# A change to a kernel

A Trainium2 kernel in Tile for eight cores. Each change is traced through the code before it is run; then its result is given, and at the end why.

## The inputs

From the reference program:

~~~python
kernel_name = 'mk_adaln_d1_jaxref_r4_e1c3d7'
~~~

The reference program's inputs, by name, type and shape, before any split over the cores:

~~~text
L0_attn_X: bfloat16 [4, 1024, 512]
L0_attn_Wq: bfloat16 [512, 512]
L0_attn_bq: bfloat16 [512]
L0_attn_Wk: bfloat16 [512, 512]
L0_attn_bk: bfloat16 [512]
L0_attn_Wv: bfloat16 [512, 512]
L0_attn_bv: bfloat16 [512]
L0_attn_Wo: bfloat16 [512, 512]
L0_attn_bo: bfloat16 [512]
L0_ffn_gate_w: bfloat16 [512, 64]
L0_ffn_bias: bfloat16 [64]
L0_ffn_w_gate: bfloat16 [64, 512, 192]
L0_ffn_w_up: bfloat16 [64, 512, 192]
L0_ffn_w_down: bfloat16 [64, 192, 512]
L0_ffn_ws_gate: bfloat16 [512, 192]
L0_ffn_ws_up: bfloat16 [512, 192]
L0_ffn_ws_down: bfloat16 [192, 512]
L0_c: bfloat16 [4, 512]
L0_wmod: bfloat16 [512, 3072]
~~~

## The kernel

This version passes the check below.

~~~python
import numpy as np
import ml_dtypes
from concourse import mybir, bass
F32 = mybir.dt.float32
BF = mybir.dt.bfloat16
F16 = mybir.dt.float16
I32 = mybir.dt.int32
U32 = mybir.dt.uint32
ACT = mybir.ActivationFunctionType
OP = mybir.AluOpType
AX = mybir.AxisListType
GRP = [list(range(8))]
ALL8 = ("core_a", "core_b", "hbm")
def input_shard_spec():
    return {
        "L0_attn_X": (("core_a", "core_b"), None, None),
        "L0_attn_Wq": ("hbm", None),
        "L0_attn_Wk": ("hbm", None),
        "L0_attn_Wv": ("hbm", None),
        "L0_attn_bq": ("hbm",),
        "L0_attn_bk": ("hbm",),
        "L0_attn_bv": ("hbm",),
        "L0_wmod": (None, ALL8),
        "L0_ffn_w_gate": (ALL8, None, None),
        "L0_ffn_w_up": (ALL8, None, None),
        "L0_ffn_w_down": (ALL8, None, None),
    }
from concourse.libnrt import CoreAddress, get_dma_mask_from_physical, logical_to_physical_core_id
def exchange(tc, out, in_, rearrange=None, repeat=None):
    with tc.collective(replica_groups=GRP, shared_outs=[out], sems=1) as cc:
        (recv,) = cc.sems
        n = cc.remote_dma_broadcast_einops(out, in_, remote_sem=recv, rearrange=rearrange, repeat=repeat)
        cc.wait_inc(recv, n, acquire=[out])
def kernel(tc, ins, outs):
    nc = tc.nc
    g = {k.replace("L0_attn_", "").replace("L0_ffn_", "").replace("L0_", ""): v for k, v in ins.items()}
    out = outs[0]
    bfnp = ml_dtypes.bfloat16
    pid = nc.vector.partition_id()
    sp_pid = nc.sync.partition_id()
    my_b = pid >> 1
    def const(pool, name, arr, dt, eng=None):
        npdt = {F32: np.float32, BF: bfnp, F16: np.float16}[dt]
        t = nc.inline_tensor(np.ascontiguousarray(arr.astype(npdt)), name="c_" + name)
        s = pool.tile(list(arr.shape), dt, name=name)
        (eng or nc.sync).dma_start(s[:], t[:])
        return s
    import contextlib
    import itertools
    with contextlib.ExitStack() as st:
        keep = st.enter_context(tc.sbuf_pool(name="keep", bufs=1))
        ps = st.enter_context(tc.psum_pool(name="ps", bufs=2))
        dram = st.enter_context(tc.tile_pool(name="dram", bufs=1, space=bass.MemoryType.DRAM))
        def psm():
            return ps.tile([128, 512], F32, name="sm", bufs=3)
        modb = keep.tile([128, 4, 2048], F32, name="modb")
        x_all = keep.tile([128, 8, 512], BF, name="x_all")
        WoT = keep.tile([128, 4, 512], BF, name="WoT")
        o_all = [keep.tile([128, 8, 128], F16, name=f"o_all{h}") for h in range(2)]
        s1 = contextlib.ExitStack()
        p1 = s1.enter_context(tc.sbuf_pool(name="ph1", bufs=1))
        s0 = contextlib.ExitStack()
        p0 = s0.enter_context(tc.sbuf_pool(name="ph0", bufs=1, side="right"))
        w2 = s0.enter_context(tc.sbuf_pool(name="w2", bufs=2, side="right"))
        mh = keep.tile([128, 8], F32, name="mh")
        nc.vector.memset(mh[:], -0.5)
        wz = p0.tile([128, 512], BF, name="wz")
        nc.vector.memset(wz[:], 0.0)
        dmy2 = p0.tile([128, 8], F32, name="dmy2")
        nc.scalar.activation(dmy2[:], mh[:], ACT.Exp)
        c_sb = p0.tile([4, 512], BF, name="c_sb")
        nc.sync.dma_start(c_sb[:], g["c"][:, :])
        qi = np.arange(128)
        NEG = -1e30
        cst = np.concatenate([np.eye(128), np.where(qi[None, :] > qi[:, None], NEG, 0.0), np.where(qi[:, None] > qi[None, :], NEG, 0.0)], axis=1)
        cb3 = const(keep, "cb3", cst, BF)
        ib, mS, mT = cb3[:, 0:128], cb3[:, 128:256], cb3[:, 256:384]
        x_sb = p0.tile([128, 8, 512], BF, name="x_sb")
        xr = g["X"][0].rearrange("(t p) d -> p t d", p=128)
        nc.sync.dma_start(x_sb[:, 0:2], xr[:, 0:2])
        wm = p0.tile([128, 4, 384], BF, name="wm")
        nc.sync.dma_start(wm[:], g["wmod"][:, :].rearrange("(k p) n -> p k n", p=128))
        for q in range(1, 4):
            nc.sync.dma_start(x_sb[:, 2 * q:2 * q + 2], xr[:, 2 * q:2 * q + 2])
        w_sb = {}
        for nm in ("Wk", "Wq", "Wv"):
            w_sb[nm] = p0.tile([128, 2, 512], BF, name=nm + "s")
            nc.sync.dma_start(w_sb[nm][:], g[nm][:, :].rearrange("(o p) d -> p o d", p=128))
        bqk = p0.tile([128, 2, 2], BF, name="bqk")
        with nc.allow_non_contiguous_dma(reason="bias columns"):
            nc.sync.dma_start(bqk[:, 0, :], g["bq"][:].rearrange("(o p) -> p o", p=128))
            nc.sync.dma_start(bqk[:, 1, :], g["bk"][:].rearrange("(o p) -> p o", p=128))
        if_ = keep.tile([128, 128], F32, name="if_")
        ih = keep.tile([128, 128], F16, name="ih")
        nc.gpsimd.tensor_copy(if_[:], ib)
        nc.gpsimd.tensor_copy(ih[:], ib)
        dmy = p0.tile([128, 8], F32, name="dmy")
        nc.gpsimd.memset(dmy[:], 1.0)
        nc.gpsimd.tensor_tensor(dmy[:], dmy[:], mh[:], OP.pow)
        warm = ps.tile([128, 512], F32, name="tr", bufs=1)
        for i in range(14):
            nc.tensor.matmul(warm[:], wz[:, 0:128], wz[:], start=True, stop=True)
        hp = contextlib.ExitStack()
        hp.enter_context(tc.high_priority())
        pt = ps.tile([128, 4, 4], BF, name="sm", bufs=3)
        for i in range(4):
            nc.tensor.transpose(pt[:, i, :], c_sb[:, i * 128:i * 128 + 128], ib[0:4, 0:4])
        cT = p0.tile([128, 16], F32, name="cT")
        nc.vector.tensor_copy(cT[:], pt[:].rearrange("p k b -> p (k b)"))
        e0 = p0.tile([128, 16], F32, name="e0")
        nc.scalar.activation(e0[:], cT[:], ACT.Exp, scale=-1.0)
        nc.vector.tensor_scalar(e0[:], e0[:], 1.0, None, op0=OP.add)
        nc.vector.reciprocal(e0[:], e0[:])
        nc.vector.tensor_tensor(e0[:], e0[:], cT[:], OP.mult)
        sT = p0.tile([128, 2, 16], BF, name="sT")
        nc.vector.tensor_copy(sT[:, 0], e0[:])
        nc.vector.tensor_tensor(sT[:, 1], e0[:], sT[:, 0], OP.subtract)
        pm = psm()
        for j in range(3):
            for i in range(8):
                nc.tensor.matmul(pm[:, j * 4:j * 4 + 4], wm[:, i % 4, j * 128:j * 128 + 128], sT[:, i // 4, (i % 4) * 4:(i % 4) * 4 + 4],
                                 start=i == 0, stop=i == 7, skip_group_check=True)
        mod_mine = p0.tile([128, 12], F32, name="mod_mine")
        nc.vector.tensor_copy(mod_mine[:], pm[:, 0:12])
        modT = p0.tile([128, 8, 12], F32, name="modT")
        exchange(tc, modT[:], mod_mine[:], repeat="R p f -> S p R f")
        mv = modT[:].rearrange("p r f -> p (r f)").rearrange("p (c b) -> p c b", b=4)
        sc1 = p0.tile([128, 8, 5], F32, name="sc1")
        nc.vector.memset(sc1[:], 0.0)
        nc.vector.tensor_copy(sc1[:, :, 0:4], mv[:, 0:8, :])
        scb = p0.tile([128, 8, 1], F32, name="scb")
        nc.vector.tensor_copy(scb[:], sc1[:, :, bass.ds(my_b, 1)])
        nc.vector.tensor_scalar(scb[:, 4:8, :], scb[:, 4:8, :], 1.0, None, op0=OP.add)
        sah = p0.tile([128, 4, 2], BF, name="sah")
        nc.vector.tensor_copy(sah[:, :, 0:1], scb[:, 0:4, :])
        nc.vector.tensor_tensor(sah[:, :, 1:2], scb[:, 0:4, :], sah[:, :, 0:1], OP.subtract)
        mf = keep.tile([128, 4, 4, 4], F32, name="mf")
        t0 = p0.tile([128, 4, 4], F32, name="t0")
        for j, sec in ((0, 2), (3, 5)):
            src = mv[:, sec * 4:sec * 4 + 4, :].rearrange("p k b -> p b k")
            nc.vector.tensor_scalar(t0[:], src, 0.0, 2.0, op0=OP.is_ge, op1=OP.mult)
            nc.vector.tensor_scalar(t0[:], t0[:], -1.0, None, op0=OP.add)
            nc.vector.tensor_tensor(mf[:, j], src, t0[:], OP.mult)
            nc.vector.scalar_tensor_tensor(mf[:, j], mf[:, j], 0.25, t0[:], OP.max, OP.mult)
        nc.vector.tensor_copy(mf[:, 1], mv[:, 12:16, :].rearrange("p k b -> p b k"))
        nc.vector.tensor_scalar(mf[:, 2], mv[:, 16:20, :].rearrange("p k b -> p b k"), 1.0, None, op0=OP.add)
        pf = ps.tile([128, 512], F32, name="tr", bufs=1)
        nc.tensor.transpose(pf[0:64, 0:128], mf[:].rearrange("p s b k -> p (s b k)"), if_[:])
        mfT = p0.tile([64, 128], F32, name="mfT")
        nc.vector.tensor_copy(mfT[:], pf[0:64, 0:128])
        moddram = dram.tile([4, 4, 512], F32, name="moddram")
        nc.sync.dma_start(moddram[:].rearrange("s b f -> (s b f)").rearrange("(r f) -> r f", f=128), mfT[:])
        for j in range(4):
            nc.sync.dma_start(modb[:, :, j * 512:j * 512 + 512], moddram[j:j + 1, :, :].to_broadcast([128, 4, 512]))
        hp.close()
        for i in range(8):
            nc.tensor.matmul(warm[:], x_sb[:, 4, 0:128], x_sb[:, 5, :], start=True, stop=True)
        for i in range(10):
            nc.tensor.matmul(warm[:], x_sb[:, 6, 0:128], x_sb[:, 7, :], start=True, stop=True)
        exchange(tc, x_all[:], x_sb[:], rearrange="R p S f -> S p R f")
        wT = {}
        for nm in ("Wk", "Wq", "Wv"):
            wt = p0.tile([128, 4, 256], BF, name=nm + "T")
            pt = ps.tile([128, 4, 256], BF, name="sm", bufs=3)
            for k in range(4):
                for o in range(2):
                    nc.tensor.transpose(pt[:, k, o * 128:o * 128 + 128], w_sb[nm][:, o, k * 128:k * 128 + 128], ib)
            nc.scalar.copy(wt[:], pt[:])
            wT[nm] = wt
        st6 = p0.tile([128, 8, 6], F32, name="st6")
        mvr = p0.tile([128, 8, 2], F32, name="mvr")
        rstd = p0.tile([128, 8], F32, name="rstd")
        nmr = p0.tile([128, 8], F32, name="nmr")
        hhi = [p0.tile([128, 4, 512], F16, name=f"hhi{n}") for n in range(2)]
        hlo = [p0.tile([128, 4, 512], F16, name=f"hlo{n}") for n in range(2)]
        xn = [p0.tile([128, 512], F32, name="xn", bufs=8) for t in range(8)]
        for n in range(2):
            for t in range(4 * n, 4 * n + 4):
                nc.vector.bn_stats(st6[:, t, :], x_sb[:, t, :])
                nc.vector.bn_aggr(mvr[:, t, :], st6[:, t, :])
            ts = slice(4 * n, 4 * n + 4)
            nc.vector.tensor_scalar(rstd[:, ts], mvr[:, ts, 1], 1e-5, None, op0=OP.add)
            nc.gpsimd.tensor_tensor(rstd[:, ts], rstd[:, ts], mh[:, ts], OP.pow)
            nc.vector.scalar_tensor_tensor(nmr[:, ts], mvr[:, ts, 0], -1.0, rstd[:, ts], OP.mult, OP.mult)
            for t in range(4 * n, 4 * n + 4):
                if t % 2:
                    nc.vector.tensor_scalar(xn[t][:], x_sb[:, t, :], rstd[:, t:t + 1], nmr[:, t:t + 1], op0=OP.mult, op1=OP.add)
                else:
                    nc.scalar.activation(xn[t][:], x_sb[:, t, :], ACT.Identity, scale=rstd[:, t:t + 1], bias=nmr[:, t:t + 1])
            for k in range(4):
                if k % 2 == 0:
                    ptw = ps.tile([128, 2, 512], F32, name="big", bufs=2)
                pt = ptw[:, k % 2, :]
                for t in range(4):
                    nc.tensor.transpose(pt[:, t * 128:t * 128 + 128], xn[4 * n + t][:, k * 128:k * 128 + 128], if_[:])
                nc.scalar.activation(hhi[n][:, k, :], pt, ACT.Identity, scale=scb[:, 4 + k, :])
                nc.vector.scalar_tensor_tensor(hlo[n][:, k, :], pt, scb[:, 4 + k, :], hhi[n][:, k, :], OP.mult, OP.subtract)
        sc = float(32.0 ** -0.25)
        pb = psm()
        for qk, nm in ((0, "Wq"), (1, "Wk")):
            for o in range(2):
                for k in range(4):
                    nc.tensor.matmul(pb[:, (qk * 2 + o) * 2:(qk * 2 + o) * 2 + 2], wT[nm][:, k, o * 128:o * 128 + 128], sah[:, k, :], start=k == 0, stop=k == 3, skip_group_check=True)
        bqs = p0.tile([128, 2, 2], F32, name="bqs")
        nc.vector.tensor_reduce(bqs[:].rearrange("p a b -> p (a b)"), pb[:, 0:8].rearrange("p (a b) -> p a b", b=2), axis=AX.X, op=OP.add)
        nc.vector.tensor_tensor(bqs[:], bqs[:], bqk[:], OP.add)
        nc.vector.tensor_scalar(bqs[:], bqs[:], sc, None, op0=OP.mult)
        sar = p0.tile([128, 4, 2, 128], BF, name="sar")
        for k in range(4):
            nc.gpsimd.tensor_copy(sar[:, k], sah[:, k, :].unsqueeze(2).to_broadcast([128, 2, 128]))
        o_mine = [p1.tile([128, 8, 128], F16, name=f"o_mine{h}") for h in range(2)]
        QS = [p1.tile([128, 4, 1024], F16, name=f"QS{o}") for o in range(2)]
        KS = [p1.tile([128, 4, 1024], F16, name=f"KS{o}") for o in range(2)]
        qn = [p1.tile([128, 1024], F16, name=f"qn{o}") for o in range(2)]
        kn = [p1.tile([128, 1024], F16, name=f"kn{o}") for o in range(2)]
        V = p1.tile([128, 8, 8, 33], F16, name="V")
        ql = [p0.tile([128, 1024], F16, name=f"ql{i}") for i in range(4)]
        one_d = nc.inline_tensor(np.concatenate([np.ones((1, 4096), np.float16), np.zeros((63, 4096), np.float16)]), name="c_one")
        def proj(o, qk, n):
            nm, nat = (("Wq", qn), ("Wk", kn))[qk]
            pq = psm()
            for i in range(8):
                src = hhi[n] if i < 4 else hlo[n]
                nc.tensor.matmul(pq[:], wT[nm][:, i % 4, o * 128:o * 128 + 128], src[:, i % 4, :], start=i == 0, stop=i == 7)
            sl_ = slice(n * 512, n * 512 + 512)
            nc.scalar.activation(nat[o][:, sl_], pq[:], ACT.Identity, scale=sc, bias=bqs[:, qk, o:o + 1])
            q32 = w2.tile([128, 512], F32, name="q32")
            nc.scalar.activation(q32[:], pq[:], ACT.Identity, scale=sc, bias=bqs[:, qk, o:o + 1])
            nc.gpsimd.tensor_tensor(ql[o * 2 + qk][:, sl_], q32[:], nat[o][:, sl_], OP.subtract)
        def stack(o, qk):
            S, nat = ((QS, qn), (KS, kn))[qk]
            lo = ql[o * 2 + qk]
            dh = dram.tile([128, 1024], F16, name=f"dh{o}{qk}")
            dl = dram.tile([128, 1024], F16, name=f"dl{o}{qk}")
            nc.sync.dma_start(dh[:], nat[o][:])
            nc.sync.dma_start(dl[:], lo[:])
            for j, src in enumerate((dh, dl, dh) if qk == 0 else (dh, dh, dl)):
                nc.sync.dma_start(S[o][j * 32:j * 32 + 32, :, :], src[:].rearrange("(h p) f -> p h f", h=4))
        proj(0, 1, 0)
        proj(0, 0, 0)
        nc.gpsimd.memset(V[:, :, :, 32:33], 1.0)
        patx = contextlib.ExitStack()
        pa_ = patx.enter_context(tc.sbuf_pool(name="pat", bufs=2))
        CHB = [[(0, 512, 512)], [(1, 512, 512)], [(2, 512, 512)], [(3, 512, 512)], [(4, 512, 512)], [(5, 640, 384), (7, 896, 128)]]
        CHA = [[(0, 0, 512)], [(1, 128, 384), (3, 384, 128)], [(2, 256, 256), (6, 768, 256)]]
        def row_max(p, order):
            o, pr = p // 2, p % 2
            for qh in order:
                full = o in stacked
                mx = pa_.tile([128, 2, 4, 2], F32, name=f"mxt{qh}")
                for i in range(4 * qh, 4 * qh + 4):
                    W = 128 * (i + 1)
                    for c0 in range(0, W, 512):
                        w = min(512, W - c0)
                        pp = ps.tile([128, 2, 512], F32, name="big", bufs=2)
                        for h in range(2):
                            r0 = 64 * pr + 32 * h
                            if full:
                                lhs, rhs = QS[o][:, 2 * pr + h, i * 128:i * 128 + 128], KS[o][:, 2 * pr + h, c0:c0 + w]
                            else:
                                lhs, rhs = qn[o][r0:r0 + 32, i * 128:i * 128 + 128], kn[o][r0:r0 + 32, c0:c0 + w]
                            nc.tensor.matmul(pp[:, h, 0:w], lhs, rhs, start=True, stop=True, skip_group_check=True)
                        if c0 + w == W:
                            for h in range(2):
                                nc.tensor.matmul(pp[:, h, w - 128:w], ib, mS, start=False, stop=True, skip_group_check=True)
                        nc.vector.tensor_reduce(mx[:, :, i % 4, c0 // 512], pp[:, :, 0:w], axis=AX.X, op=OP.max)
                        yield 0.07 + 2 * w / 960, mx[0:1, 0, i % 4, c0 // 512:c0 // 512 + 1]
                mneg = pa_.tile([128, 8], F32, name="mneg")
                if qh == 0:
                    nc.vector.tensor_scalar(mneg[:], mx[:].rearrange("p h i c -> p (h i) c")[:, :, 0], -1.0, None, op0=OP.mult)
                else:
                    nc.vector.tensor_reduce(mneg[:], mx[:].rearrange("p h i c -> p (h i) c"), axis=AX.X, op=OP.max, negate=True)
                pp = ps.tile([8, 128], F32, name="tr", bufs=1)
                nc.tensor.transpose(pp[0:8, 0:128], mneg[:], if_[:])
                mr = pa_.tile([8, 128], F16, name="mr")
                nc.scalar.copy(mr[:], pp[0:8, 0:128])
                for h in range(2):
                    nc.scalar.dma_start(QS[o][96:97, 2 * pr + h, qh * 512:qh * 512 + 512], mr[4 * h:4 * h + 4, :])
        stacked = set()
        def soft(p):
            o, pr = p // 2, p % 2
            PTs = [pa_.tile([128, 9, 512], F16, name="PT", bufs=3) for _ in range(2)]
            loc = {}
            def chunk(hh, gi, grp):
                hd = 2 * pr + hh
                pp = psm()
                c0 = 0
                for j, q0, w in grp:
                    nc.tensor.matmul(pp[:, c0:c0 + w], KS[o][:, hd, j * 128:j * 128 + 128], QS[o][:, hd, q0:q0 + w],
                                     start=c0 == 0, stop=True, skip_group_check=True)
                    if q0 == j * 128:
                        nc.tensor.matmul(pp[:, c0:c0 + 128], ib, mT, start=False, stop=True, skip_group_check=True)
                    for q in range(q0, q0 + w, 128):
                        loc[(j, q // 128)] = (gi, c0 + q - q0)
                    c0 += w
                nc.scalar.activation(PTs[hh][:, gi, :], pp[:], ACT.Exp)
            for hh in range(2):
                for gi, grp in enumerate(CHB):
                    chunk(hh, gi, grp)
                    yield 0.3
            for hh in range(2):
                for gi, grp in enumerate(CHA):
                    chunk(hh, 6 + gi, grp)
                    yield 0.3
            for hh in range(2):
                po = psm()
                for i in range(8):
                    for j in range(i + 1):
                        gi, c0 = loc[(j, i)]
                        nc.tensor.matmul(po[:, i * 33:i * 33 + 33], PTs[hh][:, gi, c0:c0 + 128], V[:, j, p * 2 + hh, :], start=j == 0, stop=j == i, skip_group_check=True)
                    if i % 2:
                        yield (0.1, 0.2, 0.35, 0.45)[i // 2]
                ou = pa_.tile([128, 8, 33], F32, name="ou")
                nc.scalar.copy(ou[:].rearrange("p i d -> p (i d)"), po[:, 0:264])
                rc = pa_.tile([128, 8, 1], F32, name="rc")
                nc.vector.reciprocal(rc[:], ou[:, :, 32:33])
                c0 = pr * 64 + hh * 32
                nc.gpsimd.tensor_tensor(o_mine[o][:, :, c0:c0 + 32], ou[:, :, 0:32], rc[:].to_broadcast([128, 8, 32]), OP.mult)
        loads = []
        def gated(src):
            if loads:
                dst, el, dr = loads.pop(0)
                nc.gpsimd.tensor_copy(el, src)
                nc.gpsimd.dma_start(dst, dr)
        steps = [0]
        def weave(main, fill, alpha):
            budget = 0.0
            for d, src in main:
                steps[0] += 1
                if steps[0] > 26:
                    gated(src)
                budget += d * alpha
                while budget > 0.0:
                    c = next(fill, None)
                    if c is None:
                        return
                    budget -= c
        def vproj():
            pbv = psm()
            for i in range(8):
                nc.tensor.matmul(pbv[:, 0:256], sar[:, i % 4, i // 4, :], wT["Wv"][:, i % 4, :], start=i == 0, stop=i == 7)
            bv2 = p0.tile([128, 256], F32, name="bv2")
            nc.vector.tensor_tensor(bv2[:], pbv[:, 0:256], bv_b[:], OP.add)
            yield 1.0
            for t in range(8):
                pv = psm()
                for k in range(4):
                    nc.tensor.matmul(pv[:, 0:256], hhi[t // 4][:, k, (t % 4) * 128:(t % 4) * 128 + 128], wT["Wv"][:, k, :], start=k == 0, stop=k == 3)
                v32 = w2.tile([128, 256], F32, name="v32")
                nc.scalar.copy(v32[:], pv[:, 0:256])
                nc.gpsimd.tensor_tensor(V[:, t, :, 0:32], v32[:].rearrange("p (h d) -> p h d", h=8),
                                        bv2[:].rearrange("p (h d) -> p h d", h=8), OP.add)
                yield 0.53
        def fill0():
            proj(0, 1, 1)
            yield 0.1
            proj(0, 0, 1)
            yield 3.6
            stack(0, 1)
            stack(0, 0)
            stacked.add(0)
            yield from vproj()
            for n in range(2):
                for qk in (1, 0):
                    proj(1, qk, n)
                    yield 2.1
            stack(1, 1)
            stack(1, 0)
            stacked.add(1)
        def maxes():
            for p in range(4):
                yield from row_max(p, (0, 1) if p == 0 else (1, 0))
        for o in range(2):
            nc.sync.dma_start(KS[o][96:128, :, :], one_d[0:32, :])
            nc.sync.dma_start(QS[o][96:128, :, :], one_d[32:64, :])
        bv_b = p0.tile([128, 256], BF, name="bv_b")
        nc.sync.dma_start(bv_b[:], g["bv"][:].unsqueeze(0).to_broadcast([128, 256]))
        main = maxes()
        weave(main, fill0(), 0.8)
        s0.close()
        pw = st.enter_context(tc.sbuf_pool(name="pw", bufs=1, side="right"))
        wg = pw.tile([128, 8, 4, 192], BF, name="wg")
        wu = pw.tile([128, 8, 4, 192], BF, name="wu")
        wd = pw.tile([96, 8, 2, 512], BF, name="wd")
        sg = pw.tile([128, 4, 192], BF, name="sg")
        su = pw.tile([128, 4, 192], BF, name="su")
        sd = pw.tile([96, 2, 512], BF, name="sd")
        for t, nm in ((wg, "w_gate"), (wu, "w_up")):
            for e in range(8):
                loads.append((t[:, e], t[0:1, e, 0, 0:1], g[nm][e, :, :].rearrange("(p k) f -> p k f", p=128)))
        loads.append((sg[:], sg[0:1, 0, 0:1], g["ws_gate"][:, :].rearrange("(k p) f -> p k f", p=128)))
        loads.append((su[:], su[0:1, 0, 0:1], g["ws_up"][:, :].rearrange("(k p) f -> p k f", p=128)))
        loads.append((sd[:], sd[0:1, 0, 0:1], g["ws_down"][:, :].rearrange("(k p) f -> p k f", p=96)))
        for e in range(8):
            loads.append((wd[:, e], wd[0:1, e, 0, 0:1], g["w_down"][e, :, :].rearrange("(k p) f -> p k f", p=96)))
        ar = np.arange
        rst = np.ones((8, 32)); rst[:, 0] = 0.0
        kbase = 6146.0 - 96.0 * ar(8)[:, None] - 768.0 * ar(8)[None, :]
        ae_e, ae_a = ar(96) % 8, ar(96) // 8
        pad = lambda m: np.concatenate([m, np.zeros((32, m.shape[1]))], axis=0)
        dm_e = pad((ae_e[:, None] == np.tile(ar(8), 8)[None, :]) * 1.0)
        dm_a = pad((ae_a[:, None] == np.repeat(ar(12), 8)[None, :]) * 1.0)
        cf = const(pw, "cf", np.concatenate([np.tile(rst.reshape(1, 256), (128, 1)),
                                             np.tile(kbase.reshape(1, 64), (128, 1)), dm_e, dm_a], axis=1), F32)
        rsts, kbs, dme, dma_ = cf[:, 0:256], cf[:, 256:320], cf[0:96, 320:384], cf[0:96, 384:480]
        cbt = const(pw, "cbt", np.concatenate([np.where(qi[:, None] < qi[None, :], 0.0, -1.0), np.ones((128, 128))], axis=1), BF)
        tri, ones = cbt[:, 0:128], cbt[:, 128:256]
        rowid = np.repeat(ar(32)[None, :] * 128 + qi[:, None] - 2048.0, 8, axis=1)
        eind = pad((ae_e[:, None] == ar(8)[None, :]) * 1.0)
        ch = const(pw, "ch", np.concatenate([rowid, eind], axis=1), F16)
        rowc, eindc = ch[:, 0:256], ch[0:96, 256:264]
        gw = keep.tile([128, 4, 64], BF, name="gw")
        bo_b = keep.tile([128, 512], BF, name="bo_b")
        eb_b = keep.tile([128, 64], BF, name="eb_b")
        pat2 = patx.enter_context(tc.sbuf_pool(name="pat2", bufs=1))
        wo_sb = pat2.tile([128, 4, 512], BF, name="wo_sb")
        nc.sync.dma_start(wo_sb[:], g["Wo"][:, :].rearrange("(o p) d -> p o d", p=128))
        nc.sync.dma_start(gw[:], g["gate_w"][:, :].rearrange("(k p) n -> p k n", p=128))
        gwf = keep.tile([128, 4, 64], F32, name="gwf")
        nc.gpsimd.tensor_copy(gwf[:], gw[:])
        ones32 = pat2.tile([128, 128], F32, name="ones32")
        nc.gpsimd.memset(ones32[:], 1.0)
        gp = pat2.tile([128, 4, 4, 64], F32, name="gp")
        gs = pat2.tile([128, 512], F32, name="gs")
        Gh = pw.tile([128, 4, 4, 64], F16, name="Gh")
        Gl = pw.tile([128, 4, 4, 64], F16, name="Gl")
        lgc = pw.tile([128, 2, 4, 64], F32, name="lgc")
        for i, sec in ((1, 1), (0, 2)):
            for b in range(4):
                nc.gpsimd.tensor_tensor(gp[:, :, b], gwf[:], mf[:, sec, b, :].unsqueeze(2).to_broadcast([128, 4, 64]), OP.mult)
            nc.vector.tensor_reduce(gs[:, i * 256:i * 256 + 256], gp[:].rearrange("p k b e -> p (b e) k"), axis=AX.X, op=OP.add)
        nc.gpsimd.tensor_copy(Gh[:], gp[:])
        nc.gpsimd.tensor_tensor(Gl[:], gp[:], Gh[:], OP.subtract)
        def prep_router():
            pc = ps.tile([128, 512], F32, name="tr", bufs=1)
            nc.tensor.matmul(pc[:], ones32[:], gs[:], start=True, stop=True)
            nc.vector.tensor_copy(lgc[:].rearrange("p i b e -> p (i b e)"), pc[:])
            yield 1.0
        def zipped(main, side, skip, every):
            for i, v in enumerate(main):
                yield v
                if i >= skip and i % every == 0:
                    w = next(side, None)
                    if w is not None:
                        yield w
            yield from side
        nc.sync.dma_start(bo_b[:], g["bo"][:].unsqueeze(0).to_broadcast([128, 512]))
        nc.sync.dma_start(eb_b[:], g["bias"][:].unsqueeze(0).to_broadcast([128, 64]))
        xg = pw.tile([128, 4, 512], F32, name="xg")
        pas = []
        def half_wo():
            for b in range(4):
                if b % 2 == 0:
                    pas.append(ps.tile([128, 2, 512], F32, name="big", bufs=2))
                pt = ps.tile([128, 2, 128], F16, name="sm", bufs=3)
                for k in range(2):
                    nc.tensor.transpose(pt[:, k, :], o_all[0][:, 2 * b + k, :], ih[:])
                oT = pw.tile([128, 2, 128], F16, name=f"oTa{b}")
                nc.vector.tensor_copy(oT[:], pt[:])
                for k in range(2):
                    nc.tensor.matmul(pas[b // 2][:, b % 2, :], oT[:, k, :], WoT[:, 2 * k, :], start=k == 0, stop=False, skip_group_check=True)
                yield 1.0
        def prep_wot():
            for kk in range(2):
                pt = ps.tile([128, 2, 512], BF, name="sm", bufs=3)
                for k in range(2):
                    for o in range(4):
                        nc.tensor.transpose(pt[:, k, o * 128:o * 128 + 128], wo_sb[:, o, (kk * 2 + k) * 128:(kk * 2 + k) * 128 + 128], ib)
                nc.scalar.copy(WoT[:, kk * 2:kk * 2 + 2, :], pt[:])
                yield 0.6
        def fill1():
            yield from soft(0)
            yield from soft(1)
            exchange(tc, o_all[0][:], o_mine[0][:], rearrange="R p S f -> S p R f")
            yield from prep_wot()
            for b in range(4):
                nc.gpsimd.tensor_tensor(xg[:, b, :], bo_b[:], modb[:, b, 0:512], OP.mult)
                nc.gpsimd.tensor_tensor(xg[:, b, :], xg[:, b, :], x_all[:, 2 * b, :], OP.add)
            yield from soft(2)
            yield from zipped(soft(3), itertools.chain(half_wo(), prep_router()), 2, 2)
        fill = fill1()
        weave(main, fill, 0.8)
        while loads:
            dst, el, dr = loads.pop(0)
            nc.gpsimd.dma_start(dst, dr)
        for _ in fill:
            pass
        exchange(tc, o_all[1][:], o_mine[1][:], rearrange="R p S f -> S p R f")
        patx.close()
        s1.close()
        p2 = st.enter_context(tc.sbuf_pool(name="ph2", bufs=1, reuse_waits="tile"))
        v2 = st.enter_context(tc.sbuf_pool(name="v2", bufs=2, reuse_waits="tile"))
        Gts = [p2.tile([128, 6, 512], BF, name=f"Gt{i}") for i in range(3)]
        dmy3 = p2.tile([128, 8], F32, name="dmy3")
        nc.scalar.activation(dmy3[:], mh[:], ACT.Sigmoid)
        x1 = xg
        h2T = p2.tile([128, 4, 4, 128], F16, name="h2T")
        sum1 = p2.tile([128, 4], F32, name="sum1")
        ssq = p2.tile([128, 4], F32, name="ssq")
        nmn = p2.tile([128, 4], F32, name="nmn")
        rs2 = p2.tile([128, 4], F32, name="rs2")
        nm2 = p2.tile([128, 4], F32, name="nm2")
        h2d = dram.tile([4, 8, 128, 512], F16, name="h2d")
        cum = p2.tile([128, 256], F32, name="cum")
        lgp = ps.tile([128, 256], F32, name="tr", bufs=1)
        A = {}
        lgf = sb_ = p2.tile([128, 4, 64], F32, name="sb_")
        bas = tmp = p2.tile([128, 4, 64], F32, name="tmp")
        def s1(b):
            pt = ps.tile([128, 2, 128], F16, name="sm", bufs=3)
            for k in range(2):
                nc.tensor.transpose(pt[:, k, :], o_all[1][:, 2 * b + k, :], ih[:])
            A["oT", b] = oT = v2.tile([128, 2, 128], F16, name="oT")
            (nc.vector.tensor_copy if b % 2 else nc.scalar.copy)(oT[:], pt[:])
        def sM(b):
            A["pa", b] = pa = pas[b // 2][:, b % 2, :]
            for k in range(2):
                nc.tensor.matmul(pa, A["oT", b][:, k, :], WoT[:, 2 * k + 1, :], start=False, stop=k == 1, skip_group_check=True)
        def sA(b):
            A["xn", b] = t1 = v2.tile([128, 512], F32, name="x2n", bufs=4)
            nc.vector.tensor_tensor(t1[:], A["pa", b], modb[:, b, 0:512], OP.mult)
            c = slice(b, b + 1)
            nc.vector.scalar_tensor_tensor(x1[:, b, :], t1[:], 1.0, xg[:, b, :], OP.mult, OP.add, accum_out=sum1[:, c])
            nc.vector.tensor_scalar(nmn[:, c], sum1[:, c], -1.0 / 512.0, None, op0=OP.mult)
            nc.scalar.activation(t1[:], x1[:, b, :], ACT.Square, bias=nmn[:, c], accum_out=ssq[:, c])
        def sB(b):
            c = slice(b, b + 1)
            nc.vector.tensor_scalar(rs2[:, c], ssq[:, c], 1.0 / 512.0, 1e-5, op0=OP.mult, op1=OP.add)
            nc.gpsimd.tensor_tensor(rs2[:, c], rs2[:, c], mh[:, c], OP.pow)
            nc.gpsimd.tensor_tensor(nm2[:, c], nmn[:, c], rs2[:, c], OP.mult)
        def sT(b):
            A["pt", b] = pt = ps.tile([128, 512], F32, name="sm", bufs=3)
            for k in range(4):
                nc.tensor.transpose(pt[:, k * 128:k * 128 + 128], x1[:, b, k * 128:k * 128 + 128], if_[:])
            A["hi", b] = hi = v2.tile([128, 512], F16, name="xb", bufs=4)
            nc.scalar.copy(hi[:], pt[:])
        def sL(b):
            A["lo", b] = lo = v2.tile([128, 512], F16, name="xb", bufs=4)
            nc.vector.tensor_tensor(lo[:], A["pt", b][:], A["hi", b][:], OP.subtract)
        def sG(b, part):
            for k in range(4):
                w = A[part, b][:, k * 128:k * 128 + 128]
                for q, G in enumerate((Gh, Gl) if part == "hi" else (Gh,)):
                    nc.tensor.matmul(lgp[:, b * 64:b * 64 + 64], w, G[:, k, b, :], start=part == "hi" and k == 0 and q == 0, stop=part == "lo" and k == 3, skip_group_check=True)
        def sX(b):
            nc.scalar.activation(A["xn", b][:], x1[:, b, :], ACT.Identity, scale=rs2[:, b:b + 1], bias=nm2[:, b:b + 1])
        def sF(b):
            nc.vector.scalar_tensor_tensor(bas[:, b, :], lgc[:, 0, b, :], nm2[:, b:b + 1], lgc[:, 1, b, :], OP.mult, OP.add)
            nc.vector.scalar_tensor_tensor(lgf[:, b, :], lgp[:, b * 64:b * 64 + 64], rs2[:, b:b + 1], bas[:, b, :], OP.mult, OP.add)
        def sm(b):
            hm = A["xn", b]
            nc.gpsimd.tensor_tensor(hm[:], hm[:], modb[:, b, 1024:1536], OP.mult)
        def sh(b):
            A["h2", b] = h2 = v2.tile([128, 512], F16, name="h2", bufs=4)
            nc.gpsimd.tensor_tensor(h2[:], A["xn", b][:], modb[:, b, 512:1024], OP.add)
        def s5(b):
            share(b, h2d[b], A["h2", b][:], repeat="R p f -> S R p f")
        def share(i, dst, src, **kw):
            n = cc.remote_dma_broadcast_einops(dst, src, remote_sem=cc.sems[i], **kw)
            cc.wait_inc(cc.sems[i], n, acquire=[dst])
        oall3 = v2.tile([128, 8, 512], BF, name="oall", bufs=1)
        nc.gpsimd.memset(oall3[:], 0.0)
        sa_ = p2.tile([96, 2, 512], BF, name="sa_")
        pgs = {}
        def h2_t(b):
            pt = ps.tile([128, 4, 128], F16, name="sm", bufs=3)
            for k in range(4):
                nc.tensor.transpose(pt[:, k, :], A["h2", b][:, k * 128:k * 128 + 128], ih[:])
            nc.scalar.copy(h2T[:, :, b, :], pt[:])
        def shared(f, u, half):
            if f not in pgs:
                pgs[f] = ps.tile([128, 1024], F32, name="big", bufs=2)
            w, c = (sg, su)[u], u * 512 + half * 256
            for k in range(4):
                nc.tensor.matmul(pgs[f][0:96, c:c + 256], w[:, k, f * 96:f * 96 + 96], h2T[:, k, 2 * half:2 * half + 2].rearrange("p b t -> p (b t)"),
                                 start=k == 0, stop=k == 3, skip_group_check=True)
        sgm = p2.tile([128, 4, 64], F32, name="sgm")
        selR = p2.tile([128, 8, 8, 4], BF, name="selR")
        codeR = p2.tile([128, 8, 8, 4], F32, name="codeR")
        Yd = dram.tile([8, 8, 96, 512], BF, name="Yd")
        selv_r, code_r = selR[:].rearrange("p c e b -> p c (e b)"), codeR[:].rearrange("p c e b -> p c (e b)")
        second = contextlib.ExitStack()
        cc = second.enter_context(tc.collective(replica_groups=GRP, shared_outs=[h2d[b] for b in range(4)] + [selv_r, code_r] + [Yd[q] for q in range(8)], sems=14))
        order = tc.manual_schedule(engines={mybir.EngineType.PE, mybir.EngineType.DVE, mybir.EngineType.Activation, mybir.EngineType.Pool})
        order.__enter__()
        s1(0)
        s1(1)
        s1(2)
        sM(0)
        sM(1)
        s1(3)
        sM(2)
        sA(0)
        sT(0)
        sM(3)
        sA(1)
        sB(0)
        sT(1)
        sG(0, "hi")
        sL(0)
        sX(0)
        sA(2)
        sB(1)
        sG(0, "lo")
        sT(2)
        sG(1, "hi")
        sL(1)
        sm(0)
        sX(1)
        sA(3)
        sB(2)
        sG(1, "lo")
        sT(3)
        sG(2, "hi")
        sL(2)
        sh(0)
        s5(0)
        sF(0)
        sB(3)
        sG(2, "lo")
        sG(3, "hi")
        sL(3)
        sG(3, "lo")
        sm(1)
        sh(1)
        s5(1)
        sF(1)
        sF(2)
        sX(2)
        sF(3)
        nc.scalar.activation(sgm[:], lgf[:], ACT.Sigmoid)
        sX(3)
        sm(2)
        sh(2)
        nc.vector.tensor_tensor(sb_[:], sgm[:], eb_b[:].unsqueeze(1).to_broadcast([128, 4, 64]), OP.add)
        gsv = sb_[:].rearrange("p b (g e) -> p (b g) e", e=8)
        H = p2.tile([128, 32, 4], F32, name="hi4")
        L = p2.tile([128, 32, 4], F32, name="lo4")
        nc.vector.tensor_tensor(H[:], gsv[:, :, 0:4], gsv[:, :, 4:8], OP.max)
        nc.vector.tensor_tensor(L[:], gsv[:, :, 0:4], gsv[:, :, 4:8], OP.min)
        n = 4
        while n > 1:
            n //= 2
            H2 = p2.tile([128, 32, n], F32, name=f"H{n}")
            L2 = p2.tile([128, 32, n], F32, name=f"L{n}")
            M2 = p2.tile([128, 32, n], F32, name=f"M{n}")
            nc.vector.tensor_tensor(M2[:], H[:, :, 0:n], H[:, :, n:2 * n], OP.min)
            nc.vector.tensor_tensor(L2[:], L[:, :, 0:n], L[:, :, n:2 * n], OP.max)
            nc.vector.tensor_tensor(H2[:], H[:, :, 0:n], H[:, :, n:2 * n], OP.max)
            nc.vector.tensor_tensor(L2[:], L2[:], M2[:], OP.max)
            H, L = H2, L2
        gsc = p2.tile([128, 4, 8], F32, name="gsc")
        nc.vector.tensor_tensor(gsc[:], H[:].rearrange("p (b g) o -> p b (g o)", b=4), L[:].rearrange("p (b g) o -> p b (g o)", b=4), OP.add)
        g8 = p2.tile([128, 4, 8], F32, name="g8")
        pen = p2.tile([128, 4, 8], F32, name="pen")
        for b in range(4):
            nc.vector.max(g8[:, b, :], gsc[:, b, :])
        nc.vector.tensor_tensor(pen[:], gsc[:], g8[:, :, 3:4].to_broadcast([128, 4, 8]), OP.is_lt)
        nc.vector.scalar_tensor_tensor(tmp[:].rearrange("p b (g e) -> p (b g) e", e=8), pen[:].rearrange("p b g -> p (b g)").unsqueeze(2).to_broadcast([128, 32, 8]),
                                       -1e30, gsv, OP.mult, OP.add)
        t8 = p2.tile([128, 4, 8], F32, name="t8")
        for b in range(4):
            nc.vector.max(t8[:, b, :], tmp[:, b, :])
        selS = p2.tile([128, 8, 8, 4], BF, name="selS")
        selv = selS[:].rearrange("p g e b -> p b g e")
        for b in range(4):
            nc.vector.tensor_scalar(selv[:, b], tmp[:, b, :].rearrange("p (g e) -> p g e", e=8), t8[:, b, 5:6], None, op0=OP.is_ge)
        h2_t(0)
        h2_t(1)
        for f, u in ((0, 0), (0, 1), (1, 0)):
            shared(f, u, 0)
        share(4, selv_r, selS[:].rearrange("p g e b -> p g (e b)"), rearrange="R p S f -> S p R f")
        s5(2)
        sm(3)
        sh(3)
        s5(3)
        for b in range(4):
            nc.vector.tensor_tensor(sgm[:, b, :].rearrange("p (g e) -> p g e", e=8), sgm[:, b, :].rearrange("p (g e) -> p g e", e=8), selv[:, b], OP.mult)
        smm = p2.tile([128, 4], F32, name="smm")
        nc.vector.tensor_reduce(smm[:], sgm[:], axis=AX.X, op=OP.add)
        nc.vector.reciprocal(smm[:], smm[:])
        nc.vector.tensor_scalar(smm[:], smm[:], 2.5, None, op0=OP.mult)
        v_e = lambda t: t.rearrange("p (e b c) -> p e b c", e=8, b=4)
        v_s = lambda t: t.rearrange("p (b m) -> p b m", b=4)
        mv_ = selR[:].rearrange("p c e b -> p e b c")
        ms_ = selR[:].rearrange("p c e b -> p b (c e)")
        hp = contextlib.ExitStack()
        hp.enter_context(tc.high_priority())
        pp = ps.tile([128, 2, 256], F32, name="tr", bufs=1)
        nc.tensor.matmul(v_e(pp[:, 1, 0:256]), ones, mv_, start=True, stop=True, skip_group_check=True)
        nc.tensor.matmul(v_s(pp[:, 0, 0:256]), tri, ms_, start=True, stop=True, skip_group_check=True)
        shared(1, 1, 0)
        h2_t(2)
        h2_t(3)
        for f, u in ((0, 0), (0, 1), (1, 0), (1, 1)):
            shared(f, u, 1)
        nc.vector.tensor_tensor_scan(cum[:], rsts, pp[:, 1, 0:256], 0.0, OP.mult, OP.add)
        pos = p2.tile([128, 256], F32, name="pos")
        nc.vector.tensor_tensor(pos[:].rearrange("p (t e) -> p t e", e=8), cum[:].rearrange("p (e t) -> p t e", e=8), pp[:, 0, 0:256].rearrange("p (t e) -> p t e", e=8), OP.add)
        val = p2.tile([128, 256], F32, name="val")
        nc.vector.scalar_tensor_tensor(v_s(val[:]), v_s(pos[:]), 96.0, ms_, OP.is_lt, OP.mult)
        pv1 = p2.tile([128, 256], F32, name="pv1")
        nc.vector.scalar_tensor_tensor(pv1[:], pos[:], 1.0, val[:], OP.add, OP.mult)
        code = p2.tile([128, 8, 8, 4], F32, name="code")
        nc.scalar.copy(code[:].rearrange("p c e b -> p b (c e)"), v_s(pv1[:]))
        share(5, code_r, code[:].rearrange("p c e b -> p c (e b)"), rearrange="R p S f -> S p R f")
        posi = p2.tile([128, 256], I32, name="posi")
        nc.vector.tensor_scalar(posi[:], pv1[:], -1.0, None, op0=OP.add)
        bmi = p2.tile([128, 256], I32, name="bmi")
        nc.vector.tensor_scalar(bmi[:], posi[:], 7, None, op0=OP.bitwise_and)
        bh = p2.tile([128, 256], F16, name="bh")
        nc.vector.tensor_copy(bh[:], bmi[:])
        ah = p2.tile([128, 256], F16, name="ah")
        nc.vector.tensor_tensor(ah[:], posi[:], bmi[:], OP.subtract)
        oA = p2.tile([128, 32, 12, 8], BF, name="oA")
        Ys = [oA[:].rearrange("p t a e -> p (t a e)")[0:96, i * 512:i * 512 + 512] for i in range(6)] + [p2.tile([96, 512], BF, name=f"Y{i}")[:] for i in (6, 7)]
        oB = p2.tile([128, 32, 8, 8], F16, name="oB")
        v_t = lambda t: t.rearrange("p (t e) -> p t e", e=8)
        for a in range(12):
            nc.vector.tensor_scalar(oA[:, :, a, :], v_t(ah[:]), 8.0 * a, None, op0=OP.is_equal)
        for j in range(8):
            nc.vector.scalar_tensor_tensor(oB[:, :, j, :], v_t(bh[:]), float(j), v_t(rowc), OP.is_equal, OP.mult)
        for f in range(2):
            ss = v2.tile([128, 512], F32, name="x2n", bufs=4)[0:96, :]
            nc.scalar.activation(ss[:], pgs[f][0:96, 0:512], ACT.Sigmoid)
            nc.vector.tensor_tensor(ss[:], ss[:], pgs[f][0:96, 0:512], OP.mult)
            nc.vector.tensor_tensor(sa_[:, f, :], ss[:], pgs[f][0:96, 512:1024], OP.mult)
        px = psm()
        for t in range(32):
            nc.tensor.matmul(px[0:96, 0:64], oA[:, t].rearrange("p a e -> p (a e)"), oB[:, t].rearrange("p j e -> p (j e)"), start=t == 0, stop=t == 31)
        pr = p2.tile([96, 8, 8], F32, name="pr")
        nc.vector.tensor_tensor(pr[:].rearrange("p j e -> p (j e)"), px[0:96, 0:64], dme, OP.mult)
        slot = p2.tile([96, 8], F32, name="slot")
        nc.vector.tensor_reduce(slot[:], pr[:], axis=AX.X, op=OP.add)
        D = p2.tile([96, 12, 8], F16, name="D")
        nc.vector.tensor_tensor(D[:], slot[:].unsqueeze(1).to_broadcast([96, 12, 8]), dma_.rearrange("p (a j) -> p a j", j=8), OP.mult)
        pi = psm()
        nc.tensor.matmul(pi[0:96, 0:8], D[:].rearrange("p a j -> p (a j)"), eindc, start=True, stop=True)
        idx = p2.tile([96, 8], U32, name="idx")
        nc.vector.tensor_scalar(idx[:], pi[0:96, 0:8], 2048.0, None, op0=OP.add)
        hp.close()
        order.__exit__(None, None, None)
        h2rows = h2d[:].rearrange("b r p f -> (b r p) f")
        B = {}
        def g0(e):
            if e < 4:
                B["xb", e] = xb = v2.tile([128, 512], F16, name="xb", bufs=4)[0:96, :]
            else:
                B["xb", e] = xb = oB[:].rearrange("p t j e -> p (t j e)")[0:96, (e - 4) * 512:(e - 3) * 512]
            nc.gpsimd.indirect_dma_start(out=xb, out_offset=None, in_=h2rows, in_offset=bass.IndirectOffsetOnAxis(ap=idx[:, e:e + 1], axis=0), compute_op=OP.bypass)
        def g0t(e):
            xb = B["xb", e]
            pt = ps.tile([128, 4, 128], F16, name="tr", bufs=1)
            for k in range(4):
                nc.tensor.transpose(pt[:, k, 0:96], xb.rearrange("s (p k) -> s k p", k=4)[:, k, :], ih[0:96, 0:96])
            XT = v2.tile([128, 4, 96], F16, name="XT")
            nc.vector.tensor_copy(XT[:], pt[:, :, 0:96])
            B["XT", e] = XT
        def g1(e):
            XT = B["XT", e]
            B["pg", e] = pg = ps.tile([96, 4, 96], F32, name="big", bufs=2)
            for f in range(4):
                w = wg if f < 2 else wu
                for k in range(4):
                    nc.tensor.matmul(pg[:, f, :], w[:, e, k, (f % 2) * 96:(f % 2) * 96 + 96], XT[:, k, :], start=k == 0, stop=k == 3, skip_group_check=True)
        def g2(e):
            pg = B["pg", e]
            sl = v2.tile([96, 2, 96], F32, name="sl")
            nc.scalar.activation(sl[:], pg[:, 0:2, :], ACT.Sigmoid)
            nc.vector.tensor_tensor(sl[:], sl[:], pg[:, 0:2, :], OP.mult)
            ae = v2.tile([96, 2, 96], BF, name="ae")
            nc.vector.tensor_tensor(ae[:], sl[:], pg[:, 2:4, :], OP.mult)
            py = psm()
            for f in range(2):
                nc.tensor.matmul(py[0:96, :], ae[:, f, :], wd[:, e, f, :], start=f == 0, stop=f == 1)
            Y = Ys[e]
            nc.scalar.copy(Y, py[0:96, :])
            B["n", e] = cc.remote_dma_broadcast_einops(Yd[e], Y, remote_sem=cc.sems[6 + e], repeat="R p f -> S R p f")
        order = tc.manual_schedule(engines={mybir.EngineType.Pool})
        order.__enter__()
        for e in range(8):
            g0(e)
        g0t(0)
        g0t(1)
        g1(0)
        g2(0)
        for e in range(1, 8):
            if e < 7:
                g0t(e + 1)
            g1(e)
            if e > 1:
                g2(e - 1)
        g2(7)
        for q in range(8):
            cc.wait_inc(cc.sems[6 + q], B["n", q], acquire=[Yd[q]])
        order.__exit__(None, None, None)
        second.close()
        crv = codeR[:].rearrange("p d e b -> p d (e b)")
        pos_c = val[:].rearrange("p (d m) -> p d m", d=8)
        nc.vector.tensor_scalar(pos_c, crv, 0.5, None, op0=OP.is_gt)
        key = pos[:].rearrange("p (d m) -> p d m", d=8)
        nc.vector.scalar_tensor_tensor(key.rearrange("p d (e b) -> p (d e) b", b=4), crv.rearrange("p d (e b) -> p (d e) b", b=4), -1.0,
                                       kbs.unsqueeze(2).to_broadcast([128, 64, 4]), OP.mult, OP.add)
        kk_ = tmp
        nc.vector.tensor_tensor(kk_[:].rearrange("p b m -> p m b"), key.rearrange("p d (e b) -> p (d e) b", b=4),
                                pos_c.rearrange("p d (e b) -> p (d e) b", b=4), OP.mult)
        k8 = p2.tile([128, 4, 8], F32, name="k8")
        for b in range(4):
            nc.vector.max(k8[:, b, :], kk_[:, b, :])
        has = p2.tile([128, 32], BF, name="has")
        nc.vector.tensor_scalar(has[:], k8[:].rearrange("p b k -> p (b k)"), 0.5, None, op0=OP.is_gt)
        pn = psm()
        nc.tensor.matmul(pn[0:1, 0:32], ones[:, 0:1], has[:], start=True, stop=True)
        fl = p2.tile([1, 32], I32, name="fl")
        nc.vector.tensor_copy(fl[:], pn[0:1, 0:32])
        kidx = p2.tile([128, 4, 8], U32, name="kidx")
        k8c = p2.tile([128, 4, 8], F32, name="k8c")
        nc.vector.tensor_scalar(k8c[:], k8[:], 2.0, -1.0, op0=OP.max, op1=OP.mult)
        nc.vector.tensor_scalar(kidx[:], k8c[:], 6145.0, None, op0=OP.add)
        for t in Gts[0:2]:
            tc.keep_in_program_order(nc.scalar.activation(t[:].rearrange("p k (c f) -> p (k c) f", f=128), ones.unsqueeze(1).to_broadcast([128, 24, 128]), ACT.Copy, scale=0.0))
        eq_ = v2.tile([128, 512], F32, name="x2n", bufs=4)
        eq = eq_[:, 0:384].rearrange("p (k m) -> p k m", k=6)
        wk = p2.tile([128, 4, 6], F32, name="wk")
        for b in range(4):
            nc.vector.tensor_tensor(eq, kk_[:, b, :].unsqueeze(1).to_broadcast([128, 6, 64]), k8[:, b, 0:6].unsqueeze(2).to_broadcast([128, 6, 64]), OP.is_equal)
            nc.vector.tensor_tensor(eq, eq, sgm[:, b, :].unsqueeze(1).to_broadcast([128, 6, 64]), OP.mult)
            nc.vector.tensor_reduce(wk[:, b, :], eq, axis=AX.X, op=OP.add)
        nc.vector.scalar_tensor_tensor(wk[:], k8[:, :, 0:6], 0.5, wk[:], OP.is_gt, OP.mult)
        nc.vector.tensor_tensor(wk[:], wk[:], smm[:].unsqueeze(2).to_broadcast([128, 4, 6]), OP.mult)
        order = tc.manual_schedule(engines={mybir.EngineType.Pool})
        order.__enter__()
        flags = {(b, k): nc.gpsimd.value_load(fl[0:1, b * 8 + k:b * 8 + k + 1]) for b in (3, 2, 1, 0) for k in (0, 2, 3, 4)}
        tc.keep_in_program_order(nc.vector.memset(Gts[2][:], 0.0))
        Yrows = Yd[:].rearrange("e r p f -> (e r p) f")
        oalls = [x_all[:]] + [t[:].rearrange("p e k f -> p (e k f)")[:, 0:4096].rearrange("p (r f) -> p r f", r=8) for t in (wg, wu)] + [oall3[:]]
        C = {}
        def c1(b):
            C["dg", b] = dg = v2.tile([128, 6, 128], BF, name="dg", bufs=3)
            for k in range(6):
                nc.scalar.activation(dg[:, k, :], ib, ACT.Copy, scale=wk[:, b, k:k + 1])
            C["Gt", b] = Gts[(3 - b) % 3]
        def c1g(b, groups):
            Gt = C["Gt", b]
            def fetch(*ks):
                for k in ks:
                    nc.gpsimd.indirect_dma_start(out=Gt[:, k, :], out_offset=None, in_=Yrows, in_offset=bass.IndirectOffsetOnAxis(ap=kidx[:, b, k:k + 1], axis=0), compute_op=OP.bypass)
            for ks in groups:
                with tc.If(flags[b, ks[0]] > 0):
                    fetch(*ks)
        def c2(b):
            dg, Gt = C["dg", b], C["Gt", b]
            po = psm()
            for f in range(2):
                nc.tensor.matmul(po[:], sa_[:, f, b * 128:b * 128 + 128], sd[:, f, :], start=f == 0, stop=False)
            for k in range(6):
                nc.tensor.matmul(po[:], dg[:, k, :], Gt[:, k, :], start=False, stop=k == 5)
            t2 = v2.tile([128, 512], F32, name="x2n", bufs=4)
            nc.vector.tensor_tensor(t2[:], po[:], modb[:, b, 1536:2048], OP.mult)
            om = v2.tile([128, 512], BF, name="om", bufs=4)
            nc.vector.tensor_tensor(om[:], t2[:], x1[:, b, :], OP.add)
            C["om", b] = om
            for arm in tc.SwitchCoreId([mybir.EngineType.Pool]):
                r = arm.logical % 8
                to0 = lambda q: logical_to_physical_core_id(arm.logical - r, arm.node_id_4) if q < 0 else get_dma_mask_from_physical(
                    logical_to_physical_core_id(arm.logical - r + q, arm.node_id_4), to0(-1))
                dst = CoreAddress.from_physical(to0(-1))
                if r:
                    cc.remote_dma(oalls[b][:, r, :], om[:], remote_sem=cc.sems[b], pid=dst.pnc, routing_id=dst.rid, dma_engine_mask=to0(r))
                else:
                    if b == 3:
                        cc.wait_entry_barrier(synchronizes=oalls)
                    cc.wait_inc(cc.sems[b], sum(to0(q).bit_count() for q in range(1, 8)), acquire=[oalls[b]])
        def c3(b):
            ob = out[b].rearrange("(r p) f -> p r f", p=128)
            with tc.If(sp_pid == 0):
                nc.sync.dma_start(ob[:, 0], C["om", b][:])
                for r in (slice(1, 5), slice(5, 8)):
                    nc.sync.dma_start(ob[:, r], oalls[b][:, r])
        with tc.collective(replica_groups=GRP, shared_outs=oalls, sems=4) as cc:
            for b in (3, 2, 1):
                c1(b)
            allk = ((0, 1), (2,), (3,), (4, 5))
            c1g(3, allk)
            c1g(2, allk)
            c1g(1, allk[0:1])
            c2(3)
            c1g(1, allk[1:4])
            c1(0)
            c1g(0, allk[0:2])
            c3(3)
            c2(2)
            c3(2)
            c1g(0, allk[2:4])
            c2(1)
            c3(1)
            c2(0)
            c3(0)
        order.__exit__(None, None, None)
~~~

## The check

Each version is built for the chip and then run in the instruction-level simulator with its race detector on. The run must end, and the outputs must be finite and agree with the reference within bounds. A version can fail by a data race, a semaphore race, a deadlock, NaN or inf, wrong values, a read of memory that it has not written, or a refusal by the build. The simulator fills memory that was never written with NaN and refuses most reads of bytes that still belong to an earlier tile. Tile gives a tile its slot at its first write; tiles of one tag take their slots in the order in which the code first writes them, while other ready work may be reordered; a deadlock over slots is found when the kernel is built. The race detector takes semaphore waits and drains, with what follows from them, as order. Queue order serves between TensorE's matmuls and transposes, except in the row-tile case below; on another engine it does not order a compute instruction's write after an earlier compute instruction's read, whatever the distance. It also counts as data races, when nothing orders them, two engines on one PSUM bank and 32-partition quadrant, reads included; two matmuls from different row tiles of one tiling mode into one bank and quadrant; and two Pool instructions in which different Q7 cores both read or both write the same 16 partitions, the cores being counted from each operand's start partition. A wait on an engine's compute instruction covers its earlier compute instructions. Most reads of SBUF or PSUM bytes last written under another tensor's name are refused, padding included.

## Change 1, to the kernel above

~~~diff
--- before.py
+++ after.py
@@ -150,8 +150,6 @@
         nc.vector.tensor_copy(mfT[:], pf[0:64, 0:128])
         moddram = dram.tile([4, 4, 512], F32, name="moddram")
         nc.sync.dma_start(moddram[:].rearrange("s b f -> (s b f)").rearrange("(r f) -> r f", f=128), mfT[:])
-        for j in range(4):
-            nc.sync.dma_start(modb[:, :, j * 512:j * 512 + 512], moddram[j:j + 1, :, :].to_broadcast([128, 4, 512]))
         hp.close()
         for i in range(8):
             nc.tensor.matmul(warm[:], x_sb[:, 4, 0:128], x_sb[:, 5, :], start=True, stop=True)
@@ -344,13 +342,14 @@
             yield 1.0
             for t in range(8):
                 pv = psm()
-                for k in range(4):
-                    nc.tensor.matmul(pv[:, 0:256], hhi[t // 4][:, k, (t % 4) * 128:(t % 4) * 128 + 128], wT["Wv"][:, k, :], start=k == 0, stop=k == 3)
+                for i in range(8):
+                    src = hhi[t // 4] if i < 4 else hlo[t // 4]
+                    nc.tensor.matmul(pv[:, 0:256], src[:, i % 4, (t % 4) * 128:(t % 4) * 128 + 128], wT["Wv"][:, i % 4, :], start=i == 0, stop=i == 7)
                 v32 = w2.tile([128, 256], F32, name="v32")
                 nc.scalar.copy(v32[:], pv[:, 0:256])
                 nc.gpsimd.tensor_tensor(V[:, t, :, 0:32], v32[:].rearrange("p (h d) -> p h d", h=8),
                                         bv2[:].rearrange("p (h d) -> p h d", h=8), OP.add)
-                yield 0.53
+                yield 0.95
         def fill0():
             proj(0, 1, 1)
             yield 0.1
@@ -378,6 +377,8 @@
         main = maxes()
         weave(main, fill0(), 0.8)
         s0.close()
+        for j in range(4):
+            nc.sync.dma_start(modb[:, :, j * 512:j * 512 + 512], moddram[j:j + 1, :, :].to_broadcast([128, 4, 512]))
         pw = st.enter_context(tc.sbuf_pool(name="pw", bufs=1, side="right"))
         wg = pw.tile([128, 8, 4, 192], BF, name="wg")
         wu = pw.tile([128, 8, 4, 192], BF, name="wu")
~~~

### Trace

1. Hunks in order.
   - Hunk one removes the four `nc.sync.dma_start(modb[...], moddram[...])` loads from the `hp` block.
   - Hunk two gives each `pv` group in `vproj` eight matmuls over `hhi` then `hlo`, PSUM tag "sm", columns 0:256. Its yield goes from 0.53 to 0.95.
   - Hunk three puts the four `modb` loads after `s0.close()`.

2. Moved loads: does any reader of `modb` come before them? The readers are `xg` in `fill1`, then `sA`, `sm`, `sh` and `c2`. `fill1` is first advanced by the second `weave`, below the new position. `moddram` is a DRAM tile of its own pool, which stays open, and its writer from `mfT` stays where it was. `modb` lies in `keep`, not in the closed `p0`. No wait went with the removed lines, since Tile derives them. The move closes at `fill = fill1()`.

3. New matmul operands: `hlo[n]` is [128, 4, 512] F16, like `hhi[n]`. The slice `src[:, i % 4, (t % 4) * 128:...]` gives [128, 128] as stationary; `wT["Wv"][:, i % 4, :]` is [128, 256] moving. At t=0, i=4 reads `hlo[0]` k=0 columns 0:128; at t=4, i=4 reads `hlo[1]` k=0; at t=7, i=7 reads `hlo[1]` k=3 columns 384:512. All four k of both tiles are written by the `scalar_tensor_tensor` in the norm loop, before `vproj`. `start` at i=0 and `stop` at i=7 make one group in one bank. `src` is local to the generator, and `k` has no later use there. Legal, and numerically the sum hi+lo.

4. The yield is not only a label: `weave` spends a budget on it. Could row maxima of a later head pair now run ahead of their projections? `row_max` yields `0.07 + 2 * w / 960`: 0.3367, 0.6033, 0.87 and 1.1367 for w = 128, 256, 384 and 512. Half qh=0 sums to 2.9467. Half qh=1 sums to 4·1.1367 + 2.9467 = 7.4933. One pair is 10.44; times alpha 0.8, 8.352. Pairs 0 and 1 together grant 16.704.

5. Fill costs before the change, cumulative: 0.1, 3.7, 4.7, eight V steps to 8.94, then the four `proj(1, qk, n)` at 11.04, 13.14, 15.24, 17.34. The `while budget > 0.0` loop issues items until the cumulative cost reaches the grant. At 16.704 the item ending at 17.34 has run, so all four projections precede pair 2.

6. After the change the V steps end at 4.7 + 7.6 = 12.3. The projections then end at 14.4 (K, n=0), 16.5 (Q, n=0), 18.6 (K, n=1) and 20.7 (Q, n=1). At 16.704 the fill passes 16.5, issues K n=1, reaches 18.6 and stops. `proj(1, 0, 1)` has not been issued.

7. The next item of `main` is `row_max(2, (1, 0))`. Here o=1, pr=0, qh=1. `full = o in stacked` is False, because `stacked.add(1)` comes after all four projections. At i=4, c0=0, w=512, h=0 the matmul takes `lhs = qn[1][0:32, 512:640]` and `rhs = kn[1][0:32, 0:512]`. The rhs was written by K n=0. The only writer of `qn[1]` columns 512:1024 is `nat[o][:, sl_]` in `proj(1, 0, 1)`, which comes later in the program.

8. Does the fill catch up in time? After that step the grant is 17.613, below 18.6; after the w=128 step, 17.883. The i=5 chunk with w=512 reads `qn[1][..., 640:768]` as well, then brings 18.79 and only now issues `proj(1, 0, 1)`. So three steps read columns nobody has written. Tile tracks dependencies in traced order, so the later write becomes a write after the read, and no reordering repairs it.

9. Is the early part of pairs 0 and 1 harmed? Pair 0's qh=1 starts at grant 2.357, where cumulative 3.7 has already issued `proj(0, 0, 1)`. This part closes. Loads through `gated` stay empty until `pw` exists.

10. Forecast: the moved loads and the added low-part matmuls hold. The dearer yield delays the last Q projection past the first row maxima of pair 2, on every schedule. The matmul should meet never-written bytes of `qn[1]`, NaN-filled. NaN further along is the next naming of the same fault, but the unwritten read is met first.

Verdict before the run: it reads memory that it has not written, or goes out of bounds (chance of passing: 4 in 100).

### Result

The version read memory that it had not written, or went out of bounds.

~~~text
concourse.bass_interp.WorkerFailure: Worker process crashed during simulation: 1 (exit code 1), 2 (exit code 1), 3 (exit code 1), 4 (exit code 1), 5 (exit code 1), 6 (exit code 1), 7 (exit code 1), 8 (exit code 1)
Worker 1 raised RuntimeError: Attempt to read data for sbuf tensor qn1_429 (id: 64) accessed memory that's uninitialized
(The other workers' errors are in this exception's `raised`, and on stderr.)
~~~

## Trying a fix

Steps 6 and 7 found it: the message's tensor qn1_429 is `qn[1]`, read before `proj(1, 0, 1)` is issued. The dearer `yield 0.95` set it off. A repair must issue that projection before pair 2; restoring 0.53 keeps every other issue in its proven order.

~~~diff
--- before.py
+++ after.py
@@ -350,5 +350,5 @@
                 nc.gpsimd.tensor_tensor(V[:, t, :, 0:32], v32[:].rearrange("p (h d) -> p h d", h=8),
                                         bv2[:].rearrange("p (h d) -> p h d", h=8), OP.add)
-                yield 0.95
+                yield 0.53
         def fill0():
             proj(0, 1, 1)
~~~

With 0.53 the item before `proj(1, 0, 1)` ends at 15.24, below the 16.704 granted by pairs 0 and 1, so both halves of `qn[1]` are written before pair 2. The eight-matmul V groups and the later `modb` loads remain. Their remaining risk is a fault hidden so far, such as a wait around the moved loads; every reader of `modb` still follows them, and `hlo` lives until `s0.close()`, so it weighs little. Chance of passing: 94 in 100.

The patched version passed the check.

The run confirms the restored issue order, with the moved loads and eight-matmul V groups kept; the patched version was not run on a chip. The patch cures the fault and gives up the dearer pacing of the V steps. "A repair must issue that projection before pair 2" is too strict: it must precede the first read of the upper half. Pair 2 could take `(0, 1)`, whose first half grants 2.357 more, reaching 19.061, past 18.6.

## Why change 1 failed

The rule is the check's refusal of unwritten reads; the program order comes from the code. Before the change, the fill's smaller costs alone put the last Q projection ahead of its reader, and the repaired order still rests on those cost numbers. A chip could be harmed: the matmul would take whatever bytes lay there, and its negated maxima go into row 96 of `QS` as the softmax shift. A moderate wrong shift divides out again through `rc`, but NaN or a large one would spoil the output.

The trace in hindsight. The forecast was right. Steps 4 to 8 decided it, and they hold on a recount: the grant of pairs 0 and 1, the fill's stopping point, and the three steps that read unwritten columns. In step 9, 2.94667 × 0.8 is 2.357, and 3.7 is already issued by then. The patched version keeps the moved `modb` loads and the `hlo` matmuls, so its result bears out steps 2 and 3 for the two together; no run tested either hunk alone. No step rested on left-out lines.

To carry over. Where yielded cost numbers pace how two generators interleave and nothing else enforces producer before consumer, recount the cumulative cost against the grant at each first read whenever a yield value, the factor between the two sides, or the order of either generator's items changes.
